# A change to a kernel

A Trainium2 kernel in raw Bass. Each change is traced through the code before it is run; then its result is given, and at the end why.

## The inputs

From the reference program:

~~~python
kernel_name = 'mk_decoder_preln_d1_seqx_r4_4e9f67'
~~~

The reference program's inputs, by name, type and shape:

~~~text
x: float32 [32, 256, 256]
ctx_1024: float32 [32, 256, 256]
fside_Bx16xSxS2_0: float32 [32, 16, 256, 256]
fside_SxS2_0: float32 [256, 256]
mask_BxS2_bf0: bool [32, 256]
L0_attn_Wq: float32 [1024, 256]
L0_attn_Wk: float32 [128, 256]
L0_attn_Wv: float32 [128, 256]
L0_attn_Wo: float32 [256, 1024]
L0_xattn_Wq: float32 [256, 256]
L0_xattn_bq: float32 [256]
L0_xattn_Wk: float32 [256, 256]
L0_xattn_bk: float32 [256]
L0_xattn_Wv: float32 [256, 256]
L0_xattn_bv: float32 [256]
L0_xattn_Wo: float32 [256, 256]
L0_xattn_bo: float32 [256]
L0_ffn_gate_w: float32 [8, 256]
L0_ffn_lb_bias: float32 [8]
L0_ffn_w1: float32 [8, 256, 256]
L0_ffn_w2: float32 [8, 256, 256]
L0_ffn_cfc: float32 [256, 256]
L0_ffn_cproj: float32 [256, 256]
~~~

## The kernel

This version passes the check below. Parts that the changes do not touch are left out, as marked.

~~~python
from contextlib import ExitStack
import concourse.bass as bass
from concourse import mybir
F32 = mybir.dt.float32
F16 = mybir.dt.float16
U32 = mybir.dt.uint32
U8 = mybir.dt.uint8
ALU = mybir.AluOpType
ACT = mybir.ActivationFunctionType
AX = mybir.AxisListType
P = 128
BATCHES, T, D = 32, 256, 256
CT = T // P
CD = D // P
AH, AD = 8, 128
BH, BD = 16, 16
NE = 8
NX = NE + 1
HID = 256
PAIRS = BH // 2
DEPTH = 4
RING = 4
SLOTS = 4
W_UP = 64.0
R_UP = 4.0
H_UP = R_UP * R_UP
MASKED = -3.0e38
EPS = 1e-5
A_SCALE = 1.0 / float(AD) ** 0.5
B_HALF = 0.5 / float(BD) ** 0.5
# ... lines 31 to 41 left out
NW = GT0 + CD * NE
ID0, TRI0, PE0, PC0, IO0 = 0, P, P + 256, P + 512, P + 513
NC = IO0 + NE
STAGE = 1024
def order(text):
    entries = [entry.replace("@", ":").split(":") for entry in text.split()]
    return [(step, int(arg), int(lag)) for step, arg, lag in entries]
ORDERS = {name: order(text) for name, text in dict(
# ... lines 50 to 60 left out
    scalar="""
        b_s:14@4 w_split:6@2 a_q:0@2 b_p:14@4 b_kv:0@3 w_split:7@2 w_split:8@2 b_s:15@4 b_p:15@4 a_q:1@2 a_s:0@2
        a_n:0@2 a_s:1@2 a_pt:0@2 a_n:1@2 a_q:2@2 a_s:2@2 c_sq:8@5 a_pt:1@2 w_split:9@2 a_s:3@2 b_v:0@3 b_o:0@4
        a_n:2@2 a_q:3@2 a_n:3@2 a_pv:0@2 a_s:4@2 a_s:5@2 a_pt:2@2 a_pv:1@2 w_split:10@2 a_n:4@2 b_s:0@3 c_ln:0@4
        b_p:0@3 a_pt:3@2 c_T:0@4 a_n:5@2 b_s:1@3 a_pv:2@2 b_p:1@3 w_split:11@2 c_f1:0@4 a_pt:4@2 c_sq:0@4
        b_s:2@3 c_f1:1@4 b_p:2@3 c_gate:0@4 c_sq:1@4 a_s:6@2 c_f1:2@4 b_s:3@3 a_pv:3@2 b_p:3@3 c_sq:2@4 c_f1:3@4
        a_s:7@2 b_s:4@3 a_pt:5@2 b_p:4@3 c_f1:4@4 a_n:6@2 b_s:5@3 a_pv:4@2 b_p:5@3 c_sq:3@4 a_pt:6@2 b_s:6@3
        c_f1:5@4 b_p:6@3 c_sq:4@4 a_n:7@2 a_pv:5@2 w_split:12@2 b_s:7@3 a_pt:7@2 b_p:7@3 a_pv:6@2 c_sq:5@4
        w_split:13@2 c_f1:6@4 b_s:8@3 w_split:14@2 w_split:15@2 a_pv:7@2 b_p:8@3 c_f1:7@4 b_s:9@3 b_p:9@3
        c_sq:6@4 w_split:3@0 b_s:10@3 b_p:10@3 a_ln:0@1 b_s:11@3 b_p:11@3 a_T:0@1 c_f1:8@4 w_split:4@1 b_s:12@3
        b_ln:0@2 b_p:12@3 c_sq:7@4 b_T:0@2 b_s:13@3 a_kv:0@1 b_p:13@3 b_q:0@2 w_split:5@1""",
    vector="""
        a_pv:1@3 b_s:1@4 a_s:6@3 w_split:10@3 b_p:0@4 c_T:0@5 a_pt:3@3 b_s:2@4 a_pv:2@3 b_p:1@4 b_s:3@4
        c_gate:0@5 c_gate:1@5 c_gate:2@5 a_s:7@3 c_gate:3@5 c_gate:4@5 c_gate:5@5 b_p:2@4 c_gate:6@5 a_pt:4@3
        w_split:11@3 c_gate:7@5 b_s:4@4 c_f2:0@5 c_gate:8@5 c_gate:9@5 b_p:3@4 c_gate:10@5 c_gate:11@5 a_r:6@3
        a_pv:3@3 b_s:5@4 c_gate:12@5 c_f2:1@5 a_r:7@3 a_pt:5@3 b_p:4@4 b_s:6@4 a_pv:4@3 b_p:5@4 c_f2:2@5
        a_pt:6@3 b_s:7@4 b_p:6@4 b_s:8@4 a_pv:5@3 w_split:12@3 c_f2:3@5 a_pt:7@3 w_split:13@3 b_p:7@4
        w_split:14@3 w_split:15@3 a_pv:6@3 b_s:9@4 a_pv:7@3 b_p:8@4 a_ln:0@2 b_s:10@4 b_p:9@4 c_f2:4@5 a_ln:1@2
        w_split:3@2 b_p:10@4 a_wo:0@3 b_s:11@4 b_ln:0@3 b_s:12@4 b_ln:1@3 b_p:11@4 c_f2:5@5 b_s:13@4 a_T:0@2
        b_p:12@4 b_T:0@3 b_mask:0@3 w_split:4@2 a_kv:0@2 b_s:14@4 w_split:5@2 b_p:13@4 a_q:0@2 w_split:6@2
        b_s:15@4 b_p:14@4 a_q:1@2 a_s:0@2 b_r:0@4 b_p:15@4 c_f2:6@5 a_r:0@2 a_s:1@2 b_kv:0@3 a_q:2@2 a_r:1@2
        a_s:2@2 a_pt:0@2 w_split:7@2 a_s:3@2 a_r:2@2 c_f2:7@5 b_n:0@4 a_q:3@2 a_pt:1@2 b_o:0@4 a_s:4@2 a_r:3@2
        w_split:8@2 c_f2:8@5 a_s:5@2 a_pv:0@2 b_wo:0@4 a_r:4@2 w_split:9@2 c_ln:0@4 a_r:5@2 c_ln:1@4 b_s:0@3
        a_pt:2@2""",
    tensor="""
        b_s:1@4 a_pt:3@3 c_T:0@5 b_s:2@4 a_pv:2@3 a_s:7@3 c_f1:0@5 a_pt:4@3 b_s:3@4 c_gate:0@5 c_f1:1@5 a_pv:3@3
        b_s:4@4 b_pv:0@4 c_f1:2@5 c_f2:0@5 c_f1:3@5 b_s:5@4 a_pt:5@3 c_f2:1@5 c_f1:4@5 b_s:6@4 a_pv:4@3 c_f2:2@5
        b_pv:1@4 b_pv:2@4 a_pt:6@3 c_f1:5@5 b_s:7@4 a_pv:5@3 b_pv:3@4 c_f2:3@5 b_s:8@4 c_f1:6@5 a_pt:7@3 b_s:9@4
        a_pv:6@3 b_pv:4@4 c_f2:4@5 a_pv:7@3 c_f1:7@5 b_s:10@4 a_wo:0@3 b_s:11@4 b_pv:5@4 c_f2:5@5 b_s:12@4
        a_T:0@2 c_f1:8@5 b_pv:6@4 b_s:13@4 b_pv:7@4 c_f2:6@5 b_s:14@4 b_T:0@3 a_kv:0@2 b_pv:8@4 b_q:0@3 a_q:0@2
        b_pv:9@4 b_s:15@4 b_kv:0@3 a_q:1@2 b_pv:10@4 b_pv:11@4 a_s:0@2 b_kv:1@3 b_pv:12@4 a_s:1@2 b_pv:13@4
        a_q:2@2 a_pt:0@2 a_s:2@2 c_f2:7@5 a_s:3@2 a_pt:1@2 b_pv:14@4 b_pv:15@4 a_q:3@2 b_o:0@4 a_s:4@2 a_pv:0@2
        c_f2:8@5 a_s:5@2 b_wo:0@4 a_pt:2@2 a_pv:1@2 a_s:6@2 b_s:0@3""",
).items()}
LAGS = 6
def after(batch, per_batch, n):
    if isinstance(batch, int):
        return max(batch * per_batch + n, 0)
    return batch * per_batch + n
N_PIECES = (NW + STAGE - 1) // STAGE
A_PIECES = -(-XQ0 // STAGE)
def build(nc, x_d, ctx_d, bias_d, mask_d, pad_d, wpair_d, cst_d, bq_d, bk_d, bv_d, bo_d, lb_d, stk_d, out_d):
    with ExitStack() as ctx:
        def sb(name, shape, dt=F32):
            return ctx.enter_context(nc.sbuf_tensor(name, shape, dt))
        def bank(name):
            return ctx.enter_context(nc.psum_tensor(name, [P, 512], F32))
        def sem(name):
            return ctx.enter_context(nc.semaphore(name))
# ... lines 110 to 116 left out
        iota = cst[:, IO0:IO0 + NE]
# ... lines 118 to 125 left out
        lb = sb("lb", [P, NE])
# ... lines 127 to 178 left out
        b_o = sb("b_out", [P, CT, D])
        b_oh = sb("b_oT_hi", [P, CD, T], F16)
        b_ol = sb("b_oT_lo", [P, CD, T], F16)
        c_r = sb("c_relu", [P, 2, 2 * T])
        c_h = sb("c_hidden", [P, 2 * T])
        c_hh = sb("c_hidden_hi", [P, 2, 2 * T], F16)
        c_hl = sb("c_hidden_lo", [P, 2, 2 * T], F16)
        g_lg = sb("g_logits", [P, CT, NE])
        g_sel = sb("g_biased", [P, CT, NE])
        g_top = sb("g_top", [P, CT, 8])
        g_idx = sb("g_idx", [P, CT, 8], U32)
        g_idf = sb("g_idx_f", [P, CT, 2])
        g_m1 = sb("g_mask1", [P, CT, NE])
        g_m2 = sb("g_mask2", [P, CT, NE])
        g_ex = sb("g_exp", [P, CT, NE])
        g_e1 = sb("g_exp1", [P, CT, NE])
        g_sg = sb("g_sigmoid", [P, CT, NE])
        g_w = sb("g_w", [P, CT, NE])
        g_s = sb("g_sum", [P, CT])
        g_s1 = sb("g_sum1", [P, CT])
        g_si = sb("g_inv", [P, CT])
        g_we = sb("g_weights", [P, CT, NE])
        ps_as, ps_apt, ps_am = bank("ps_a_scores"), bank("ps_a_probsT"), bank("ps_a_misc")
        ps_bs, ps_bp, ps_bm = bank("ps_b_scores"), bank("ps_b_probs"), bank("ps_b_misc")
        ps_c1, ps_c2 = bank("ps_c_hidden"), bank("ps_c_out")
        ln_bank = {"a": ps_am, "b": ps_c1, "c": ps_c1}
        s_cst = sem("consts_loaded")
        s_stage = [sem(f"stage_loaded{n}") for n in range(SLOTS)]
        s_hi, s_lo, s_fix = sem("w_hi_ready"), sem("w_lo_ready"), sem("pool_setup_ready")
        s_bias = [sem(f"bias_loaded{n}") for n in range(SLOTS)]
        s_xln, s_xres, s_ctx = sem("x_ln_loaded"), sem("x_res_loaded"), sem("ctx_loaded")
        s_out = sem("out_stored")
# ... lines 211 to 237 left out
        b_s_ps, b_t_ok, b_e_ok = sem("b_scores_in_psum"), sem("b_neg_scores_ready"), sem("b_exp_ready")
        b_i_ok = sem("b_inv_ready")
        b_ph_ok, b_p_ok = sem("b_probs_hi_ready"), sem("b_probs_hi_lo_ready")
        b_pT_ok = [sem(f"b_probsT_loaded{n}") for n in range(RING)]
        b_pv_ps, b_of_ok, b_oT_ps = sem("b_pv_in_psum"), sem("b_out_ready"), sem("b_oT_in_psum")
        b_oh_ok, b_o_ok = sem("b_oT_hi_ready"), sem("b_oT_ready")
        b_res_ok, b_wo_ps, x2_ok = sem("x1_bo_ready"), sem("b_wo_in_psum"), sem("x2_ready")
        c_g_ps, c_gd, c_ex = sem("c_logits_in_psum"), sem("c_gate_steps"), sem("c_gate_exp")
        c_f1_ps, c_r_ok, c_sq_ok = sem("c_hidden_in_psum"), sem("c_relu_ready"), sem("c_square_ready")
        c_hh_ok, c_h_ok = sem("c_hidden_hi_ready"), sem("c_hidden_ready")
        c_f2_ps, c_a_ok = sem("c_out_in_psum"), sem("c_acc_ready")
        s_carry = sem("carrier")
        GATE_STEPS = 19
        pieces = [(n * STAGE, min(NW, (n + 1) * STAGE)) for n in range(N_PIECES)]
        N_CONST = 7
        FIX = 7
        STACK = 16 * 8
        def carry_waits(eng):
            eng.sem_inc(s_carry, 1)
        def stage_count(n):
            return 16 * (n // SLOTS + 1)
        def walk(engine, steps, i):
            for name, arg, lag in ORDERS[engine]:
                if isinstance(i, int):
                    if 0 <= i - lag < BATCHES:
                        steps[name](i - lag, arg)
                else:
                    steps[name](i if lag == 0 else i - lag, arg)
        def iterations(eng, engine, steps):
            for i in range(BATCHES + LAGS):
                walk(engine, steps, i)
        block = ctx.enter_context(nc.Block())
        @block.sync
        def _(sp):
# ... lines 272 to 276 left out
            sp.dma_start(bo[:, :], bo_d).then_inc(s_cst, 16)
            sp.dma_start(lb[:, :], lb_d).then_inc(s_cst, 16)
            sp.dma_start(half_mask[:, :], mask_d).then_inc(s_cst, 16)
            sp.dma_start(ctx_f[:, :, :], ctx_d[0]).then_inc(s_ctx, 16)
# ... lines 281 to 290 left out
            def a_ln(b, _):
                sp.wait_ge(b_res_ok, after(b, 1, 0))
                sp.wait_ge(s_xn["b"], after(b, 2, 0))
                sp.dma_start(x1[:, :, :], x_d[b]).then_inc(s_xres, 16)
            def a_T(b, _):
                sp.wait_ge(s_lnT["a"], after(b, 1, 1))
                if not (isinstance(b, int) and b == BATCHES - 1):
                    sp.dma_start(x_ln[:, :, :], x_d[b + 1]).then_inc(s_xln, 16)
            def b_load(b, p):
                sp.wait_ge(b_t_ok, after(b, BH, 2 * p + 2))
                q = p + SLOTS
                if q < PAIRS:
                    sp.dma_start(bias[:, p % SLOTS, :], bias_d[b * PAIRS + q]).then_inc(s_bias[p % SLOTS], 16)
                elif not (isinstance(b, int) and b == BATCHES - 1):
                    sp.dma_start(bias[:, p % SLOTS, :], bias_d[b * PAIRS + q]).then_inc(s_bias[p % SLOTS], 16)
            def b_split_q(b, _):
                if not (isinstance(b, int) and b == BATCHES - 1):
                    sp.wait_ge(b_cl, after(b, 1, 1))
                    sp.dma_start(ctx_f[:, :, :], ctx_d[b + 1]).then_inc(s_ctx, 16)
            def b_store_k(b, _):
                sp.wait_ge(b_kl_ok, after(b, 1, 1))
                carry_waits(sp)
                sp.wait_ge(b_kst_ok, after(b, STACK, 0))
                sp.dma_start(stk_d[1].rearrange("r m p t -> p r m t"), b_k2[:, :, :, :]).then_inc(b_k_dram, 16)
            def b_store_q(b, _):
                sp.wait_ge(b_ql_ok, after(b, 1, 1))
                carry_waits(sp)
                sp.wait_ge(b_qst_ok, after(b, STACK, 0))
                sp.dma_start(stk_d[0].rearrange("r m p t -> p r m t"), b_q2[:, :, :, :]).then_inc(b_q_dram, 16)
            def stacked(kind, part, head):
                return stk_d[kind, part].rearrange("m (p h d) t -> h d (m p) t", h=2, d=BD)[head]
            def b_stack_k(b, _):
                sp.wait_ge(b_k_dram, after(b, 16, 16))
                carry_waits(sp)
                sp.wait_ge(b_s_ps, after(b, BH, 0))
                for head, k in enumerate((k_even, k_odd)):
                    for r in range(4):
                        at = 64 * head + BD * r
                        sp.dma_start(k[at:at + BD, :, :],
                                     stacked(1, r % 2, head)).then_inc(b_kst_ok, 16)
            def b_stack_q(b, _):
                sp.wait_ge(b_q_dram, after(b, 16, 16))
                carry_waits(sp)
                sp.wait_ge(b_s_ps, after(b, BH, 0))
                for head in range(2):
                    for r in range(4):
                        at = 64 * head + BD * r
                        sp.dma_start(q_stack[at:at + BD, :, :],
                                     stacked(0, r // 2, head)).then_inc(b_qst_ok, 16)
            def b_pT_load(b, j):
                head = b * BH + j
                sp.wait_ge(b_p_ok, head + 1)
                sp.wait_ge(b_pv_ps, max(head + 1 - RING, 0))
                sp.dma_start_transpose(b_pT[:, head % RING, :, :, :, :].rearrange("p c r s t -> p (c r s) t"),
                                       b_p2[:, j % DEPTH, :, :, :].rearrange("p c r t -> p (c r t)")).then_inc(
                                           b_pT_ok[head % RING], 16)
            def b_mask_row(b, _):
                if not (isinstance(b, int) and b == BATCHES - 1):
                    sp.wait_ge(b_m_ok, after(b, 1, 1))
                    sp.dma_start(pad[:, :], pad_d[b + 1]).then_inc(s_pad, 16)
            def c_f2(b, e):
                if e == NX - 1:
                    sp.wait_ge(c_a_ok, after(b, NX, NX))
                    sp.dma_start(out_d[b], acc[:, :, :]).then_inc(s_out, 16)
# ... lines 355 to 359 left out
        def _(gp):
# ... lines 361 to 365 left out
            gp.wait_ge(s_cst, 16 * N_CONST)
            gp.tensor_scalar(half_mask[:, :], half_mask[:, :], 0.5, None, ALU.mult).then_inc(s_fix, 1)
            gp.tensor_scalar(bq_half[:, :], bq[:, :], B_HALF, None, ALU.mult).then_inc(s_fix, 1)
            gp.wait_ge(s_fix, FIX)
            def ln_rstd(st):
                def step(b, _):
                    L = ln[st]
                    gp.wait_ge(s_var[st], after(b, 2, 2))
                    gp.tensor_tensor(L["ve"][:, :], L["mv"][:, :, 1], eps[:, :], ALU.add).then_inc(s_ve[st], 1)
                    gp.tensor_tensor(L["nmean"][:, :], zeros[:, 0:CT], L["mv"][:, :, 0],
                                     ALU.subtract).then_inc(s_ve[st], 1)
# ... lines 377 to 379 left out
                    gp.wait_ge(s_rstd[st], after(b, 1, 1))
                    gp.tensor_tensor(L["nmr"][:, :], L["nmean"][:, :], L["rstd"][:, :], ALU.mult).then_inc(s_nmr[st], 1)
                return step
            def a_kv(b, _):
                gp.wait_ge(a_kh_ok, after(b, 1, 1))
                gp.wait_ge(a_s_ps, after(b, AH, 0))
                gp.tensor_tensor(a_kl[:, :], a_k[:, :], a_kh[:, :], ALU.subtract).then_inc(a_kl_ok, 1)
            def a_q_lo(b, r):
                gp.wait_ge(a_qh_ok, after(b, 4, r + 1))
                gp.wait_ge(a_s_ps, after(b, AH, 2 * r + 2 - AH))
                gp.tensor_tensor(a_ql[:, 2 * r:2 * r + 2, :], a_q[:, r % 2, :, :], a_qh[:, 2 * r:2 * r + 2, :],
                                 ALU.subtract).then_inc(a_ql_ok, 1)
            def b_kv(b, _):
                gp.wait_ge(s_ctx, after(b, 16, 16))
                gp.wait_ge(b_v_ps, after(b, 1, 0))
                for m in range(CD):
                    last = gp.tensor_tensor(ctx_h[:, m, :], ctx_f[:, m, :], zeros[:, :], ALU.add)
                last.then_inc(b_ch, 1)
                gp.wait_ge(b_ch, after(b, 1, 1))
                gp.tensor_tensor(ctx_l[:, :, :], ctx_f[:, :, :], ctx_h[:, :, :], ALU.subtract).then_inc(b_cl, 1)
            def b_split_k(b, _):
                gp.wait_ge(b_kh_ok, after(b, 2, 2))
                gp.wait_ge(b_kf_ok, after(b, 2, 2))
                gp.wait_ge(b_k_dram, after(b, 16, 0))
                gp.tensor_tensor(b_k2[:, 1, :, :], b_kf[:, :, :], b_k2[:, 0, :, :], ALU.subtract).then_inc(b_kl_ok, 1)
            def b_split_q(b, _):
                gp.wait_ge(b_qh_ok, after(b, 2, 2))
                gp.wait_ge(b_qf_ok, after(b, 2, 2))
                gp.wait_ge(b_q_dram, after(b, 16, 0))
                gp.tensor_tensor(b_q2[:, 1, :, :], b_qf[:, :, :], b_q2[:, 0, :, :], ALU.subtract).then_inc(b_ql_ok, 1)
            def b_v_lo(b, _):
                gp.wait_ge(b_vh_ok, after(b, 1, 1))
                gp.wait_ge(b_pv_ps, after(b, BH, 0))
                gp.tensor_tensor(b_vl[:, :, :], b_vf[:, :, :], b_vh[:, :, :], ALU.subtract).then_inc(b_vl_ok, 1)
            def b_comb(b, j):
                p = j // 2
                slot = p % SLOTS
                if j == 0:
                    gp.wait_ge(b_m_ok, after(b, 1, 1))
                if j % 2 == 0:
                    gp.wait_ge(s_bias[slot], after(b, 32, 16 * (p // SLOTS + 1)))
                part = bias[:, slot, (j % 2) * 512:(j % 2) * 512 + 512]
                gp.tensor_tensor(part, part, b_mask[:, :], ALU.add).then_inc(b_c_ok, 1)
            def b_res(b, _):
                gp.wait_ge(x1_ok, after(b, 1, 1))
                gp.wait_ge(x2_ok, after(b, 1, 0))
                for c in range(CT):
                    last = gp.tensor_tensor(x1_bo[:, c, :], x1[:, c, :], bo[:, :], ALU.add)
                last.then_inc(b_res_ok, 1)
            def c_f1(b, e):
                gp.wait_ge(c_r_ok, after(b, NX, e + 1))
                gp.wait_ge(c_h_ok, after(b, NX, e))
                gp.tensor_tensor(c_h[:, :], c_r[:, e % 2, :], c_r[:, e % 2, :], ALU.mult).then_inc(c_sq_ok, 1)
            def c_lo(b, e):
                u = e % 2
                gp.wait_ge(c_sq_ok, after(b, NX, e + 1))
                gp.wait_ge(c_hh_ok, after(b, NX, e + 1))
                gp.wait_ge(c_f2_ps, after(b, NX, e - 1))
                gp.tensor_tensor(c_hl[:, u, :], c_h[:, :], c_hh[:, u, :], ALU.subtract).then_inc(c_h_ok, 1)
# ... lines 439 to 443 left out
        def _(act):
            def w_hi(n):
                a, z = pieces[n]
                act.wait_ge(s_stage[n % SLOTS], stage_count(n))
                act.activation(wh[:, a:z], bias[:, n % SLOTS, 0:z - a], ACT.Copy, scale=W_UP).then_inc(s_hi, 1)
            def w_split(b, n):
                if isinstance(b, int) and b == 0:
                    w_hi(n)
# ... lines 452 to 455 left out
            def ln_xn(st, x):
                def step(b, _):
                    L = ln[st]
                    act.wait_ge(s_nmr[st], after(b, 1, 1))
                    act.wait_ge(s_lnT[st], after(b, 1, 0))
                    for c in range(CT):
                        act.activation(L["xn"][:, c, :], x[:, c, :], ACT.Identity, bias=L["nmr"][:, c:c + 1],
                                       scale=L["rstd"][:, c:c + 1]).then_inc(s_xn[st], 1)
                return step
            def ln_hi(st, free_sem, per_batch):
                def step(b, _):
                    L = ln[st]
                    act.wait_ge(s_lnT[st], after(b, 1, 1))
                    act.wait_ge(free_sem, after(b, per_batch, 0))
                    act.activation(L["hi"][:, :, :], ln_bank[st][:, :].rearrange("p (k t) -> p k t", k=CD),
                                   ACT.Copy).then_inc(s_xh[st], 1)
                return step
            def a_kv(b, _):
                act.wait_ge(a_kv_ps, after(b, 1, 1))
                act.wait_ge(a_kl_ok, after(b, 1, 0))
                act.activation(a_k[:, :], ps_am[:, 0:T], ACT.Identity, bias=pe_first, scale=1.0 / W_UP).then_inc(a_kv_ok, 1)
                act.wait_ge(a_pv_ps, after(b, AH, 0))
                act.activation(a_vh[:, :, :], ps_am[:, T:2 * T].rearrange("p (c d) -> p c d", c=CT), ACT.Copy,
                               scale=1.0 / W_UP).then_inc(a_kv_ok, 1)
                act.wait_ge(a_kv_ok, after(b, 2, 1))
                act.wait_ge(a_s_ps, after(b, AH, 0))
                act.activation(a_kh[:, :], a_k[:, :], ACT.Copy).then_inc(a_kh_ok, 1)
            def a_q_hi(b, r):
                act.wait_ge(a_q_ok, after(b, 4, r + 1))
                act.wait_ge(a_s_ps, after(b, AH, 2 * r + 2 - AH))
                act.activation(a_qh[:, 2 * r:2 * r + 2, :], a_q[:, r % 2, :, :], ACT.Copy).then_inc(a_qh_ok, 1)
            def a_s(b, h):
                u, d = h % 2, h % DEPTH
                act.wait_ge(a_t_ok, after(b, AH, h + 1))
                act.wait_ge(a_pt_ps, after(b, AH, h - DEPTH + 1))
                act.activation(a_p[:, d, 0:128], a_t[:, u, 0:128], ACT.Exp, bias=a_mx[:, u, 0:1], scale=-1.0,
                               accum_out=a_sum[:, d, 0:1])
                act.activation(a_p[:, d, 128:384], a_t[:, u, 128:384], ACT.Exp, bias=a_mx[:, u, 1:2], scale=-1.0,
                               accum_out=a_sum[:, d, 1:2]).then_inc(a_e_ok, 1)
            def a_n(b, h):
                u = h % DEPTH
                act.wait_ge(a_i_ok, after(b, AH, h + 1))
                act.activation(a_p[:, u, 0:128], a_p[:, u, 0:128], ACT.Copy, scale=a_inv[:, u, 0:1])
                act.activation(a_p[:, u, 128:384], a_p[:, u, 128:384], ACT.Copy,
                               scale=a_inv[:, u, 1:2]).then_inc(a_n_ok, 1)
            def a_pt(b, h):
                act.wait_ge(a_pt_ps, after(b, AH, h + 1))
                act.wait_ge(a_pv_ps, after(b, AH, h - 1))
                act.activation(a_pTh[:, h % 2, :], ps_apt[:, 0:384], ACT.Copy).then_inc(a_pth_ok, 1)
            def a_pv(b, h):
                act.wait_ge(a_pv_ps, after(b, AH, h + 1))
                act.wait_ge(a_wo_ps, after(b, 1, 0))
                act.activation(a_oh[:, h, :], ps_am[:, 0:T], ACT.Copy).then_inc(a_oh_ok, 1)
            def b_kv(b, _):
                act.wait_ge(b_k_ps, after(b, 1, 1))
                act.wait_ge(b_kl_ok, after(b, 1, 0))
                act.wait_ge(b_k_dram, after(b, 16, 0))
                for m in range(CD):
                    act.activation(b_k2[:, 0, m, :], ps_c1[:, m * T:(m + 1) * T], ACT.Identity, bias=bk[:, m:m + 1],
                                   scale=1.0 / W_UP).then_inc(b_kh_ok, 1)
                for m in range(CD):
                    act.activation(b_kf[:, m, :], ps_c1[:, m * T:(m + 1) * T], ACT.Identity, bias=bk[:, m:m + 1],
                                   scale=1.0 / W_UP).then_inc(b_kf_ok, 1)
            def b_q(b, _):
                act.wait_ge(b_q_ps, after(b, 1, 1))
                act.wait_ge(b_ql_ok, after(b, 1, 0))
                act.wait_ge(b_q_dram, after(b, 16, 0))
                for m in range(CD):
                    act.activation(b_q2[:, 0, m, :], ps_c1[:, m * T:(m + 1) * T], ACT.Identity, bias=bq_half[:, m:m + 1],
                                   scale=B_HALF / W_UP).then_inc(b_qh_ok, 1)
                for m in range(CD):
                    act.activation(b_qf[:, m, :], ps_c1[:, m * T:(m + 1) * T], ACT.Identity, bias=bq_half[:, m:m + 1],
                                   scale=B_HALF / W_UP).then_inc(b_qf_ok, 1)
            def b_v_hi(b, _):
                act.wait_ge(b_vf_ok, after(b, 1, 1))
                act.wait_ge(b_pv_ps, after(b, BH, 0))
                act.activation(b_vh[:, :, :], b_vf[:, :, :], ACT.Copy).then_inc(b_vh_ok, 1)
            def b_s(b, j):
                u = j % 2
                act.wait_ge(b_t_ok, after(b, BH, j + 1))
                act.wait_ge(b_p_ok, after(b, BH, j))
                if j == 0:
                    act.wait_ge(b_i_ok, after(b, 1, 0))
                act.activation(ps_bp[:, 0:T], b_t[:, u, 0, :], ACT.Exp, bias=b_mx[:, u, 0:1], scale=-1.0,
                               accum_out=b_sum[:, 0, j:j + 1])
                act.activation(ps_bp[:, T:2 * T], b_t[:, u, 1, :], ACT.Exp, bias=b_mx[:, u, 1:2], scale=-1.0,
                               accum_out=b_sum[:, 1, j:j + 1]).then_inc(b_e_ok, 1)
            def b_p_hi(b, j):
                act.wait_ge(b_e_ok, after(b, BH, j + 1))
                free = b * BH + j - DEPTH
                if free >= 0:
                    act.wait_ge(b_pT_ok[free % RING], 16 * (free // RING + 1))
                act.activation(b_p2[:, j % DEPTH, :, 0, :], ps_bp[:, :].rearrange("p (c t) -> p c t", c=CT),
                               ACT.Copy).then_inc(b_ph_ok, 1)
            def b_o_hi(b, _):
                act.wait_ge(b_oT_ps, after(b, 1, 1))
                act.wait_ge(b_wo_ps, after(b, 1, 0))
                act.activation(b_oh[:, :, :], ps_bm[:, :].rearrange("p (m t) -> p m t", m=CD),
                               ACT.Copy).then_inc(b_oh_ok, 1)
            def c_gate(b, _):
                act.wait_ge(c_gd, after(b, GATE_STEPS, 1))
                act.wait_ge(c_gd, after(b, GATE_STEPS, 0))
                act.activation(g_ex[:, :, :], g_lg[:, :, :], ACT.Exp, scale=-1.0).then_inc(c_ex, 1)
            def c_f1(b, e):
                act.wait_ge(c_f1_ps, after(b, NX, e + 1))
                act.wait_ge(c_sq_ok, after(b, NX, e - 1))
                act.wait_ge(c_hh_ok, after(b, NX, e - 1))
                act.activation(c_r[:, e % 2, :], ps_c1[:, :], ACT.Relu, scale=R_UP / W_UP).then_inc(c_r_ok, 1)
            def c_sq(b, e):
                act.wait_ge(c_r_ok, after(b, NX, e + 1))
                act.wait_ge(c_f2_ps, after(b, NX, e - 1))
                act.activation(c_hh[:, e % 2, :], c_r[:, e % 2, :], ACT.Square).then_inc(c_hh_ok, 1)
# ... lines 568 to 573 left out
        def _(dve):
            def w_lo(n):
                dve.wait_ge(s_hi, n + 1)
                a, z = pieces[n]
                dve.scalar_tensor_tensor(out=wl[:, a:z], in0=bias[:, n % SLOTS, 0:z - a], scalar=W_UP,
                                         in1=wh[:, a:z], op0=ALU.mult, op1=ALU.subtract).then_inc(s_lo, 1)
            def w_split(b, n):
                if isinstance(b, int) and b == 0:
                    w_lo(n)
# ... lines 583 to 587 left out
            def ln_parts(st, x, x_ok, x_count):
                def step(b, part):
                    L = ln[st]
# ... lines 591 to 601 left out
            def ln_lo(st):
                def step(b, _):
                    L = ln[st]
                    dve.wait_ge(s_xh[st], after(b, 1, 1))
                    dve.tensor_tensor(L["lo"][:, :, :], ln_bank[st][:, :].rearrange("p (k t) -> p k t", k=CD),
                                      L["hi"][:, :, :], ALU.subtract).then_inc(s_xl[st], 1)
                return step
            def a_wo(b, _):
                dve.wait_ge(a_wo_ps, after(b, 1, 1))
                dve.wait_ge(s_xres, after(b, 16, 16))
                dve.scalar_tensor_tensor(out=x1[:, :, :], in0=ps_am[:, :].rearrange("p (c d) -> p c d", c=CT),
                                         scalar=1.0 / W_UP, in1=x1[:, :, :], op0=ALU.mult,
                                         op1=ALU.add).then_inc(x1_ok, 1)
            def a_kv(b, _):
                dve.wait_ge(a_kv_ok, after(b, 2, 2))
                dve.wait_ge(a_pv_ps, after(b, AH, 0))
                dve.scalar_tensor_tensor(out=a_vl[:, :, :], in0=ps_am[:, T:2 * T].rearrange("p (c d) -> p c d", c=CT),
                                         scalar=1.0 / W_UP, in1=a_vh[:, :, :], op0=ALU.mult,
                                         op1=ALU.subtract).then_inc(a_vl_ok, 1)
            def a_pt(b, h):
                dve.wait_ge(a_pth_ok, after(b, AH, h + 1))
                dve.wait_ge(a_pv_ps, after(b, AH, h - 1))
                dve.tensor_tensor(a_pTl[:, h % 2, :], ps_apt[:, 0:384], a_pTh[:, h % 2, :],
                                  ALU.subtract).then_inc(a_pt_ok, 1)
            def a_pv(b, h):
                dve.wait_ge(a_oh_ok, after(b, AH, h + 1))
                dve.wait_ge(a_wo_ps, after(b, 1, 0))
                dve.tensor_tensor(a_ol[:, h, :], ps_am[:, 0:T], a_oh[:, h, :], ALU.subtract).then_inc(a_o_ok, 1)
            def a_qp(b, r):
                dve.wait_ge(a_q_ps, after(b, 4, r + 1))
                dve.wait_ge(a_ql_ok, after(b, 4, r - 1))
                for n in range(2):
                    last = dve.scalar_tensor_tensor(out=a_q[:, r % 2, n, :], in0=ps_am[:, n * T:(n + 1) * T],
                                                    scalar=1.0 / W_UP, in1=pe_t, op0=ALU.mult, op1=ALU.add)
                last.then_inc(a_q_ok, 1)
            def a_s(b, h):
                u = h % 2
                dve.wait_ge(a_s_ps, after(b, AH, h + 1))
                dve.wait_ge(a_e_ok, after(b, AH, h - 1))
                carry_waits(dve)
                dve.tensor_tensor_reduce(out=a_t[:, u, 0:128], in0=ps_as[:, 0:128], in1=tri[:, 128:256], scale=-A_SCALE,
                                         scalar=3.0e38, op0=ALU.add, op1=ALU.min, accum_out=a_mx[:, u, 0:1])
                dve.tensor_tensor_reduce(out=a_t[:, u, 128:384], in0=ps_as[:, 128:384], in1=tri, scale=-A_SCALE,
                                         scalar=3.0e38, op0=ALU.add, op1=ALU.min,
                                         accum_out=a_mx[:, u, 1:2]).then_inc(a_t_ok, 1)
            def a_r(b, h):
                u = h % DEPTH
                dve.wait_ge(a_e_ok, after(b, AH, h + 1))
                dve.reciprocal(a_inv[:, u, :], a_sum[:, u, :]).then_inc(a_i_ok, 1)
            def b_kv(b, _):
                dve.wait_ge(b_v_ps, after(b, 1, 1))
                dve.wait_ge(b_vl_ok, after(b, 1, 0))
                for c in range(CT):
                    last = dve.scalar_tensor_tensor(out=b_vf[:, c, :], in0=ps_c1[:, c * D:(c + 1) * D], scalar=1.0 / W_UP,
                                                    in1=bv[:, :], op0=ALU.mult, op1=ALU.add)
                last.then_inc(b_vf_ok, 1)
            def b_mask_row(b, _):
                dve.wait_ge(s_pad, after(b, 16, 16))
                dve.wait_ge(b_c_ok, after(b, BH, 0))
                for c in range(CT):
                    last = dve.scalar_tensor_tensor(out=b_mask[:, c * T:(c + 1) * T], in0=pad[:, :].bitcast(U8),
                                                    scalar=MASKED,
                                                    in1=half_mask[:, c * T:(c + 1) * T], op0=ALU.mult, op1=ALU.add)
                last.then_inc(b_m_ok, 1)
# ... lines 666 to 678 left out
            def b_p_lo(b, j):
                dve.wait_ge(b_ph_ok, after(b, BH, j + 1))
                dve.tensor_tensor(b_p2[:, j % DEPTH, :, 1, :], ps_bp[:, :].rearrange("p (c t) -> p c t", c=CT),
                                  b_p2[:, j % DEPTH, :, 0, :], ALU.subtract).then_inc(b_p_ok, 1)
            def b_r(b, _):
                dve.wait_ge(b_e_ok, after(b, BH, BH))
                dve.wait_ge(b_of_ok, after(b, 1, 0))
                dve.reciprocal(b_inv[:, :, :], b_sum[:, :, :]).then_inc(b_i_ok, 1)
            def b_n(b, _):
                dve.wait_ge(b_pv_ps, after(b, BH, BH))
                dve.wait_ge(b_i_ok, after(b, 1, 1))
                dve.wait_ge(b_oT_ps, after(b, 1, 0))
                dve.tensor_tensor(b_o[:, :, :].rearrange("p c (h d) -> p (c h) d", d=BD),
                                  ps_bm[:, :].rearrange("p (g d) -> p g d", d=BD),
                                  b_inv[:, :, :].rearrange("p c h -> p (c h)").unsqueeze(2).to_broadcast([P, CT * BH, BD]),
                                  ALU.mult).then_inc(b_of_ok, 1)
            def b_o_lo(b, _):
                dve.wait_ge(b_oh_ok, after(b, 1, 1))
                dve.wait_ge(b_wo_ps, after(b, 1, 0))
                dve.tensor_tensor(b_ol[:, :, :], ps_bm[:, :].rearrange("p (m t) -> p m t", m=CD),
                                  b_oh[:, :, :], ALU.subtract).then_inc(b_o_ok, 1)
            def b_wo(b, _):
                dve.wait_ge(b_wo_ps, after(b, 1, 1))
                dve.wait_ge(b_res_ok, after(b, 1, 1))
                dve.wait_ge(c_a_ok, after(b, NX, 0))
                dve.scalar_tensor_tensor(out=x2[:, :, :], in0=ps_bm[:, :].rearrange("p (c d) -> p c d", c=CT),
                                         scalar=1.0 / W_UP, in1=x1_bo[:, :, :], op0=ALU.mult,
                                         op1=ALU.add).then_inc(x2_ok, 1)
            def c_gate(b, part):
                G = GATE_STEPS
                if part == 0:
                    dve.wait_ge(c_g_ps, after(b, 1, 1))
                    dve.wait_ge(c_gd, after(b, G, 0))
                    dve.tensor_scalar(g_lg[:, :, :], ps_c2[:, 0:CT * NE].rearrange("p (c e) -> p c e", c=CT),
                                      1.0 / W_UP, None, ALU.mult).then_inc(c_gd, 1)
                elif part == 1:
                    dve.wait_ge(c_gd, after(b, G, 1))
                    for c in range(CT):
                        dve.tensor_tensor(g_sel[:, c, :], g_lg[:, c, :], lb[:, :], ALU.add).then_inc(c_gd, 1)
                elif part == 2:
                    dve.wait_ge(c_gd, after(b, G, 3))
                    carry_waits(dve)
                    for c in range(CT):
                        dve.max(g_top[:, c, :], g_sel[:, c, :]).then_inc(c_gd, 1)
                elif part == 3:
                    dve.wait_ge(c_gd, after(b, G, 5))
                    carry_waits(dve)
                    for c in range(CT):
                        dve.max_index(g_idx[:, c, :], g_top[:, c, :], g_sel[:, c, :]).then_inc(c_gd, 1)
                elif part == 4:
                    dve.wait_ge(c_ex, after(b, 1, 1))
                    dve.tensor_scalar(g_e1[:, :, :], g_ex[:, :, :], 1.0, None, ALU.add).then_inc(c_gd, 1)
                elif part == 5:
                    dve.wait_ge(c_gd, after(b, G, 8))
                    dve.tensor_copy(g_idf[:, :, :], g_idx[:, :, 0:2]).then_inc(c_gd, 1)
                    dve.reciprocal(g_sg[:, :, :], g_e1[:, :, :]).then_inc(c_gd, 1)
                elif part == 6:
                    dve.wait_ge(c_gd, after(b, G, 10))
                    for c in range(CT):
                        dve.tensor_scalar(g_m1[:, c, :], iota, g_idf[:, c, 0:1], None,
                                          ALU.is_equal).then_inc(c_gd, 1)
                elif part == 7:
                    dve.wait_ge(c_gd, after(b, G, 12))
                    for c in range(CT):
                        dve.scalar_tensor_tensor(out=g_m2[:, c, :], in0=iota, scalar=g_idf[:, c, 1:2],
                                                 in1=g_m1[:, c, :], op0=ALU.is_equal, op1=ALU.add).then_inc(c_gd, 1)
                elif part == 8:
                    dve.wait_ge(c_gd, after(b, G, 14))
                    dve.tensor_tensor(g_w[:, :, :], g_m2[:, :, :], g_sg[:, :, :], ALU.mult).then_inc(c_gd, 1)
                elif part == 9:
                    dve.wait_ge(c_gd, after(b, G, 15))
                    dve.reduce_sum(g_s[:, :], g_w[:, :, :], axis=AX.X).then_inc(c_gd, 1)
                elif part == 10:
                    dve.wait_ge(c_gd, after(b, G, 16))
                    dve.tensor_scalar(g_s1[:, :], g_s[:, :], 1e-6, None, ALU.add).then_inc(c_gd, 1)
                elif part == 11:
                    dve.wait_ge(c_gd, after(b, G, 17))
                    dve.reciprocal(g_si[:, :], g_s1[:, :]).then_inc(c_gd, 1)
                else:
                    dve.wait_ge(c_gd, after(b, G, 18))
                    for c in range(CT):
                        last = dve.tensor_scalar(g_we[:, c, :], g_w[:, c, :], g_si[:, c:c + 1], 1.0 / (W_UP * H_UP),
                                                 ALU.mult, ALU.mult)
                    last.then_inc(c_gd, 1)
            def c_f2(b, e):
                dve.wait_ge(c_f2_ps, after(b, NX, e + 1))
                if e == 0:
                    dve.wait_ge(s_out, after(b, 16, 0))
                    dve.scalar_tensor_tensor(out=acc[:, :, :], in0=ps_c2[:, :].rearrange("p (c d) -> p c d", c=CT),
                                             scalar=1.0 / (W_UP * H_UP), in1=x2[:, :, :], op0=ALU.mult,
                                             op1=ALU.add).then_inc(c_a_ok, 1)
                    return
                dve.wait_ge(c_a_ok, after(b, NX, e))
                if e == 1:
                    dve.wait_ge(c_gd, after(b, GATE_STEPS, GATE_STEPS))
                for c in range(CT):
                    last = dve.scalar_tensor_tensor(out=acc[:, c, :], in0=ps_c2[:, c * D:(c + 1) * D],
                                                    scalar=g_we[:, c, e - 1:e], in1=acc[:, c, :],
                                                    op0=ALU.mult, op1=ALU.add)
                last.then_inc(c_a_ok, 1)
# ... lines 779 to 785 left out
        def _(pe):
# ... lines 787 to 789 left out
            def weights(b, end):
                if isinstance(b, int) and b == 0:
                    pe.wait_ge(s_lo, (end + STAGE - 1) // STAGE)
            def pair_product(out, stat, mov, full=False, chunks=CD):
                parts = [("h", "h"), ("h", "l"), ("l", "h")] + ([("l", "l")] if full else [])
                for k in range(chunks):
                    for n, (s, m) in enumerate(parts):
                        last = pe.matmul(out, stat(s, k), mov(m, k), start=(k == 0 and n == 0),
                                         stop=(k == chunks - 1 and n == len(parts) - 1))
                return last
            def w(part, at, width):
                return (wh if part == "h" else wl)[:, at:at + width]
            def tokens(st):
                L = ln[st]
                return lambda part, k, c0=0, n=T: (L["hi"] if part == "h" else L["lo"])[:, k, c0:c0 + n]
            def context(part, k, c0=0, n=T):
                return (ctx_h if part == "h" else ctx_l)[:, k, c0:c0 + n]
            def ln_T(st):
                def step(b, _):
                    L = ln[st]
# ... lines 810 to 824 left out
            def a_kv(b, _):
                pe.wait_ge(s_xl["a"], after(b, 1, 1))
                pair_product(ps_am[:, 0:T], lambda s, k: w(s, WK0 + k * AD, AD), lambda m, k: ta(m, k))
                for c in range(CT):
                    last = pair_product(ps_am[:, T + c * AD:T + (c + 1) * AD], lambda s, k: ta(s, k, c * P, P),
                                        lambda m, k: w(m, WV0 + k * AD, AD))
                last.then_inc(a_kv_ps, 1)
            def a_qp(b, r):
                if r == 0:
                    pe.wait_ge(a_vl_ok, after(b, 1, 1))
                else:
                    pe.wait_ge(a_q_ok, after(b, 4, r))
                for n in range(2):
                    h = 2 * r + n
                    last = pair_product(ps_am[:, n * T:(n + 1) * T],
                                        lambda s, k: w(s, WQ0 + k * AH * AD + h * AD, AD), lambda m, k: ta(m, k))
                last.then_inc(a_q_ps, 1)
            def a_s(b, h):
                if h == 0:
                    pe.wait_ge(a_kl_ok, after(b, 1, 1))
                pe.wait_ge(a_ql_ok, after(b, 4, h // 2 + 1))
                pe.wait_ge(a_t_ok, after(b, AH, h))
                for out, q0, keys in [(ps_as[:, 0:128], 0, P), (ps_as[:, 128:384], P, T)]:
                    for n, (q, k) in enumerate([(a_qh, a_kh), (a_qh, a_kl), (a_ql, a_kh)]):
                        last = pe.matmul(out, q[:, h, q0:q0 + P], k[:, 0:keys], start=(n == 0), stop=(n == 2))
                last.then_inc(a_s_ps, 1)
            def a_pt(b, h):
                u = h % DEPTH
                pe.wait_ge(a_n_ok, after(b, AH, h + 1))
                pe.wait_ge(a_pt_ok, after(b, AH, h))
                pe.transpose(ps_apt[:, 0:128], a_p[:, u, 0:128], ident)
                pe.transpose(ps_apt[:, 128:256], a_p[:, u, 128:256], ident)
                pe.transpose(ps_apt[:, 256:384], a_p[:, u, 256:384], ident).then_inc(a_pt_ps, 1)
            def a_pv(b, h):
                u = h % 2
                pe.wait_ge(a_pt_ok, after(b, AH, h + 1))
# ... lines 861 to 868 left out
            def a_wo(b, _):
                weights(b, XO0)
                pe.wait_ge(a_o_ok, after(b, AH, AH))
                for c in range(CT):
                    last = pair_product(ps_am[:, c * D:(c + 1) * D],
                                        lambda s, h: (a_oh if s == "h" else a_ol)[:, h, c * P:(c + 1) * P],
                                        lambda m, h: w(m, WO0 + h * D, D), chunks=AH)
                last.then_inc(a_wo_ps, 1)
            def b_kv(b, part):
                weights(b, WO0)
                pe.wait_ge(b_cl, b + 1)
# ... lines 880 to 891 left out
            def b_q(b, _):
                weights(b, XK0)
                pe.wait_ge(s_xl["b"], after(b, 1, 1))
                for m in range(CD):
                    last = pair_product(ps_c1[:, m * T:(m + 1) * T], lambda s, k: w(s, XQ0 + k * D + m * P, P),
                                        lambda mm, k: tb(mm, k))
                last.then_inc(b_q_ps, 1)
            def b_s(b, j):
                if j == 0:
                    pe.wait_ge(b_qst_ok, after(b, STACK, STACK))
                    pe.wait_ge(b_kst_ok, after(b, STACK, STACK))
                pe.wait_ge(b_t_ok, after(b, BH, j))
                k = k_even if j % 2 == 0 else k_odd
                for c in range(CT):
                    last = pe.matmul(ps_bs[:, c * T:(c + 1) * T], q_stack[:, j // 2, c * P:(c + 1) * P], k[:, j // 2, :],
                                     start=True, stop=True)
                last.then_inc(b_s_ps, 1)
# ... lines 909 to 922 left out
            def b_o_T(b, _):
                pe.wait_ge(b_of_ok, after(b, 1, 1))
                for m in range(CD):
                    for c in range(CT):
                        last = pe.transpose(ps_bm[:, m * T + c * P:m * T + (c + 1) * P], b_o[:, c, m * P:(m + 1) * P], ident)
                last.then_inc(b_oT_ps, 1)
            def b_wo(b, _):
                weights(b, W10)
                pe.wait_ge(b_o_ok, after(b, 1, 1))
                for c in range(CT):
                    last = pair_product(ps_bm[:, c * D:(c + 1) * D],
                                        lambda s, g: (b_oh if s == "h" else b_ol)[:, g, c * P:(c + 1) * P],
                                        lambda m, g: w(m, XO0 + g * D, D))
                last.then_inc(b_wo_ps, 1)
            def c_gate(b, _):
                weights(b, NW)
                pe.wait_ge(s_xl["c"], after(b, 1, 1))
                pe.wait_ge(c_a_ok, after(b, NX, 0))
                for c in range(CT):
                    last = pair_product(ps_c2[:, c * NE:(c + 1) * NE], lambda s, k: tc(s, k, c * P, P),
                                        lambda m, k: w(m, GT0 + k * NE, NE), full=True)
                last.then_inc(c_g_ps, 1)
            def c_f1(b, e):
                weights(b, W10 + (e + 1) * CD * HID)
                if e == 0:
                    pe.wait_ge(s_xl["c"], after(b, 1, 1))
                else:
                    pe.wait_ge(c_r_ok, after(b, NX, e))
                for m in range(2):
                    last = pair_product(ps_c1[:, m * T:(m + 1) * T],
                                        lambda s, k: w(s, W10 + (e * CD + k) * HID + m * P, P), lambda mm, k: tc(mm, k))
                last.then_inc(c_f1_ps, 1)
            def c_f2(b, e):
                weights(b, W20 + (e + 1) * 2 * D)
                pe.wait_ge(c_h_ok, after(b, NX, e + 1))
                if e == 0:
                    pe.wait_ge(c_gd, after(b, GATE_STEPS, 1))
                else:
                    pe.wait_ge(c_a_ok, after(b, NX, e))
                for c in range(CT):
                    last = pair_product(ps_c2[:, c * D:(c + 1) * D],
                                        lambda s, m: (c_hh if s == "h" else c_hl)[:, e % 2,
                                                                                  m * T + c * P:m * T + (c + 1) * P],
                                        lambda mm, m: w(mm, W20 + (e * 2 + m) * D, D))
                last.then_inc(c_f2_ps, 1)
            iterations(pe, "tensor", dict(a_T=ln_T("a"), b_T=ln_T("b"), c_T=ln_T("c"),
                                a_kv=a_kv, a_q=a_qp, a_s=a_s, a_pt=a_pt, a_pv=a_pv, a_wo=a_wo, b_kv=b_kv, b_q=b_q,
                                b_s=b_s, b_pv=b_pv, b_o=b_o_T, b_wo=b_wo, c_gate=c_gate, c_f1=c_f1,
                                c_f2=c_f2))
def constants():
    import numpy as np
# ... lines 974 to 986 left out
def kernel(**inputs):
# ... lines 988 to 991 left out
    def chunks(m):
        return m.reshape(-1, P, m.shape[1]).transpose(1, 0, 2).reshape(P, -1)
# ... lines 994 to 1000 left out
    def rows(m):
        return m.reshape(-1, CT, P, m.shape[-1]).transpose(0, 2, 1, 3)
# ... lines 1003 to 1020 left out
    args = [nc.dram_tensor(k, v.shape, mybir.dt.from_np(v.dtype), kind="ExternalInput").ap() for k, v in arrays.items()]
    args.append(nc.dram_tensor("qk_scratch", (2, 2, CD, P, T), F16, kind="Internal").ap())
    args.append(nc.dram_tensor("out_x", (BATCHES, P, CT, D), F32, kind="ExternalOutput").ap())
# ... lines 1024 to 1028 left out
~~~

## The check

Each version is built for the chip and then run in the instruction-level simulator with its race detector on. The run must end, and the outputs must be finite and agree with the reference within bounds. A version can fail by a data race, a semaphore race, a deadlock, NaN or inf, wrong values, a read of memory that it has not written, or a refusal by the build. The simulator fills memory that was never written with NaN and refuses most reads of bytes that still belong to an earlier tile. The race detector takes semaphore waits and drains, with what follows from them, as order. Queue order serves between TensorE's matmuls and transposes, except in the row-tile case below; on another engine it does not order a compute instruction's write after an earlier compute instruction's read, whatever the distance. It also counts as data races, when nothing orders them, two engines on one PSUM bank and 32-partition quadrant, reads included; two matmuls from different row tiles of one tiling mode into one bank and quadrant; and two Pool instructions in which different Q7 cores both read or both write the same 16 partitions, the cores being counted from each operand's start partition. A wait on an engine's compute instruction covers its earlier compute instructions. Most reads of SBUF or PSUM bytes last written under another tensor's name are refused, padding included.

## Change 1, to the kernel above

~~~diff
--- before.py
+++ after.py
@@ -72,8 +72,8 @@
     vector="""
         a_pv:1@3 b_s:1@4 a_s:6@3 w_split:10@3 b_p:0@4 c_T:0@5 a_pt:3@3 b_s:2@4 a_pv:2@3 b_p:1@4 b_s:3@4
         c_gate:0@5 c_gate:1@5 c_gate:2@5 a_s:7@3 c_gate:3@5 c_gate:4@5 c_gate:5@5 b_p:2@4 c_gate:6@5 a_pt:4@3
-        w_split:11@3 c_gate:7@5 b_s:4@4 c_f2:0@5 c_gate:8@5 c_gate:9@5 b_p:3@4 c_gate:10@5 c_gate:11@5 a_r:6@3
-        a_pv:3@3 b_s:5@4 c_gate:12@5 c_f2:1@5 a_r:7@3 a_pt:5@3 b_p:4@4 b_s:6@4 a_pv:4@3 b_p:5@4 c_f2:2@5
+        w_split:11@3 c_gate:7@5 c_gate:8@5 c_gate:9@5 c_gate:10@5 c_gate:11@5 c_gate:12@5 b_s:4@4    b_p:3@4   a_r:6@3
+        a_pv:3@3 b_s:5@4  c_f2:0@5 c_f2:1@5 a_r:7@3 a_pt:5@3 b_p:4@4 b_s:6@4 a_pv:4@3 b_p:5@4 c_f2:2@5
         a_pt:6@3 b_s:7@4 b_p:6@4 b_s:8@4 a_pv:5@3 w_split:12@3 c_f2:3@5 a_pt:7@3 w_split:13@3 b_p:7@4
         w_split:14@3 w_split:15@3 a_pv:6@3 b_s:9@4 a_pv:7@3 b_p:8@4 a_ln:0@2 b_s:10@4 b_p:9@4 c_f2:4@5 a_ln:1@2
         w_split:3@2 b_p:10@4 a_wo:0@3 b_s:11@4 b_ln:0@3 b_s:12@4 b_ln:1@3 b_p:11@4 c_f2:5@5 b_s:13@4 a_T:0@2
@@ -188,14 +188,9 @@
         g_top = sb("g_top", [P, CT, 8])
         g_idx = sb("g_idx", [P, CT, 8], U32)
         g_idf = sb("g_idx_f", [P, CT, 2])
-        g_m1 = sb("g_mask1", [P, CT, NE])
-        g_m2 = sb("g_mask2", [P, CT, NE])
         g_ex = sb("g_exp", [P, CT, NE])
-        g_e1 = sb("g_exp1", [P, CT, NE])
         g_sg = sb("g_sigmoid", [P, CT, NE])
-        g_w = sb("g_w", [P, CT, NE])
         g_s = sb("g_sum", [P, CT])
-        g_s1 = sb("g_sum1", [P, CT])
         g_si = sb("g_inv", [P, CT])
         g_we = sb("g_weights", [P, CT, NE])
         ps_as, ps_apt, ps_am = bank("ps_a_scores"), bank("ps_a_probsT"), bank("ps_a_misc")
@@ -247,7 +242,7 @@
         c_hh_ok, c_h_ok = sem("c_hidden_hi_ready"), sem("c_hidden_ready")
         c_f2_ps, c_a_ok = sem("c_out_in_psum"), sem("c_acc_ready")
         s_carry = sem("carrier")
-        GATE_STEPS = 19
+        GATE_STEPS = 18
         pieces = [(n * STAGE, min(NW, (n + 1) * STAGE)) for n in range(N_PIECES)]
         N_CONST = 7
         FIX = 7
@@ -706,58 +701,61 @@
                                          op1=ALU.add).then_inc(x2_ok, 1)
             def c_gate(b, part):
                 G = GATE_STEPS
+                logits, exp1, first, both, chosen = [
+                    ps_c2[:, n * CT * NE:(n + 1) * CT * NE].rearrange("p (c e) -> p c e", c=CT) for n in range(5)]
+                total = ps_c2[:, 5 * CT * NE:5 * CT * NE + CT]
                 if part == 0:
                     dve.wait_ge(c_g_ps, after(b, 1, 1))
                     dve.wait_ge(c_gd, after(b, G, 0))
-                    dve.tensor_scalar(g_lg[:, :, :], ps_c2[:, 0:CT * NE].rearrange("p (c e) -> p c e", c=CT),
+                    dve.tensor_scalar(g_lg[:, :, :], logits,
                                       1.0 / W_UP, None, ALU.mult).then_inc(c_gd, 1)
                 elif part == 1:
-                    dve.wait_ge(c_gd, after(b, G, 1))
-                    for c in range(CT):
-                        dve.tensor_tensor(g_sel[:, c, :], g_lg[:, c, :], lb[:, :], ALU.add).then_inc(c_gd, 1)
+                    dve.wait_ge(c_gd, after(b, G, 0))
+                    dve.scalar_tensor_tensor(out=g_sel[:, :, :], in0=logits, scalar=1.0 / W_UP,
+                                             in1=lb[:, None, :].to_broadcast([P, CT, NE]), op0=ALU.mult,
+                                             op1=ALU.add).then_inc(c_gd, 1)
                 elif part == 2:
-                    dve.wait_ge(c_gd, after(b, G, 3))
+                    dve.wait_ge(c_gd, after(b, G, 2))
                     carry_waits(dve)
                     for c in range(CT):
                         dve.max(g_top[:, c, :], g_sel[:, c, :]).then_inc(c_gd, 1)
                 elif part == 3:
-                    dve.wait_ge(c_gd, after(b, G, 5))
+                    dve.wait_ge(c_gd, after(b, G, 4))
                     carry_waits(dve)
                     for c in range(CT):
                         dve.max_index(g_idx[:, c, :], g_top[:, c, :], g_sel[:, c, :]).then_inc(c_gd, 1)
                 elif part == 4:
                     dve.wait_ge(c_ex, after(b, 1, 1))
-                    dve.tensor_scalar(g_e1[:, :, :], g_ex[:, :, :], 1.0, None, ALU.add).then_inc(c_gd, 1)
+                    dve.tensor_scalar(exp1, g_ex[:, :, :], 1.0, None, ALU.add).then_inc(c_gd, 1)
                 elif part == 5:
-                    dve.wait_ge(c_gd, after(b, G, 8))
+                    dve.wait_ge(c_gd, after(b, G, 7))
                     dve.tensor_copy(g_idf[:, :, :], g_idx[:, :, 0:2]).then_inc(c_gd, 1)
-                    dve.reciprocal(g_sg[:, :, :], g_e1[:, :, :]).then_inc(c_gd, 1)
+                    dve.reciprocal(g_sg[:, :, :], exp1).then_inc(c_gd, 1)
                 elif part == 6:
-                    dve.wait_ge(c_gd, after(b, G, 10))
+                    dve.wait_ge(c_gd, after(b, G, 9))
                     for c in range(CT):
-                        dve.tensor_scalar(g_m1[:, c, :], iota, g_idf[:, c, 0:1], None,
-                                          ALU.is_equal).then_inc(c_gd, 1)
+                        dve.tensor_scalar(first[:, c, :], iota, g_idf[:, c, 0:1], None, ALU.is_equal).then_inc(c_gd, 1)
                 elif part == 7:
-                    dve.wait_ge(c_gd, after(b, G, 12))
+                    dve.wait_ge(c_gd, after(b, G, 11))
                     for c in range(CT):
-                        dve.scalar_tensor_tensor(out=g_m2[:, c, :], in0=iota, scalar=g_idf[:, c, 1:2],
-                                                 in1=g_m1[:, c, :], op0=ALU.is_equal, op1=ALU.add).then_inc(c_gd, 1)
+                        dve.scalar_tensor_tensor(out=both[:, c, :], in0=iota, scalar=g_idf[:, c, 1:2],
+                                                 in1=first[:, c, :], op0=ALU.is_equal, op1=ALU.add).then_inc(c_gd, 1)
                 elif part == 8:
+                    dve.wait_ge(c_gd, after(b, G, 13))
+                    dve.tensor_tensor(chosen, both, g_sg[:, :, :], ALU.mult).then_inc(c_gd, 1)
+                elif part == 9:
                     dve.wait_ge(c_gd, after(b, G, 14))
-                    dve.tensor_tensor(g_w[:, :, :], g_m2[:, :, :], g_sg[:, :, :], ALU.mult).then_inc(c_gd, 1)
-                elif part == 9:
+                    dve.reduce_sum(g_s[:, :], chosen, axis=AX.X).then_inc(c_gd, 1)
+                elif part == 10:
                     dve.wait_ge(c_gd, after(b, G, 15))
-                    dve.reduce_sum(g_s[:, :], g_w[:, :, :], axis=AX.X).then_inc(c_gd, 1)
-                elif part == 10:
+                    dve.tensor_scalar(total, g_s[:, :], 1e-6, None, ALU.add).then_inc(c_gd, 1)
+                elif part == 11:
                     dve.wait_ge(c_gd, after(b, G, 16))
-                    dve.tensor_scalar(g_s1[:, :], g_s[:, :], 1e-6, None, ALU.add).then_inc(c_gd, 1)
-                elif part == 11:
+                    dve.reciprocal(g_si[:, :], total).then_inc(c_gd, 1)
+                else:
                     dve.wait_ge(c_gd, after(b, G, 17))
-                    dve.reciprocal(g_si[:, :], g_s1[:, :]).then_inc(c_gd, 1)
-                else:
-                    dve.wait_ge(c_gd, after(b, G, 18))
                     for c in range(CT):
-                        last = dve.tensor_scalar(g_we[:, c, :], g_w[:, c, :], g_si[:, c:c + 1], 1.0 / (W_UP * H_UP),
+                        last = dve.tensor_scalar(g_we[:, c, :], chosen[:, c, :], g_si[:, c:c + 1], 1.0 / (W_UP * H_UP),
                                                  ALU.mult, ALU.mult)
                     last.then_inc(c_gd, 1)
             def c_f2(b, e):
@@ -956,7 +954,7 @@
                 weights(b, W20 + (e + 1) * 2 * D)
                 pe.wait_ge(c_h_ok, after(b, NX, e + 1))
                 if e == 0:
-                    pe.wait_ge(c_gd, after(b, GATE_STEPS, 1))
+                    pe.wait_ge(c_gd, after(b, GATE_STEPS, GATE_STEPS))
                 else:
                     pe.wait_ge(c_a_ok, after(b, NX, e))
                 for c in range(CT):
~~~

### Trace

1. The hunks in order.
 - The `vector` order moves `c_gate:8` to `c_gate:12` up, directly behind `c_gate:7`. It moves `c_f2:0@5` down, behind `b_s:5@4`.
 - SBUF tensors `g_m1`, `g_m2`, `g_e1`, `g_w`, `g_s1` are removed.
 - `GATE_STEPS` goes from 19 to 18.
 - `c_gate` on `dve` places `exp1`, `first`, `both`, `chosen`, `total` in bank `ps_c2`. Part 1 becomes one instruction that reads PSUM logits, and every later `c_gd` threshold drops by one.
 - `pe` `c_f2` at `e == 0` waits for all gate steps rather than 1.

2. Columns. CT*NE is 16, so logits take 0:16, `exp1` 16:32, `first` 32:48, `both` 48:64, `chosen` 64:80 and `total` 80:82. The bank has 512 fp32 columns, so everything fits, and no scratch range overlaps another.

3. Semaphore count for b = 0. Part 0 gives 1 and part 1 gives 2. Part 2 waits 2, gives 4. Part 3 waits 4, gives 6. Part 4 gives 7. Part 5 waits 7, gives 9. Part 6 waits 9, gives 11. Part 7 waits 11, gives 13. Parts 8 to 11 wait 13, 14, 15, 16 and give 14, 15, 16, 17. Part 12 waits 17 and gives 18, with only its `last` incrementing. The total matches `GATE_STEPS`. For b = 1 the first wait is 18, and for b = 31 the last value is 576; `after` scales by the same G on `act` and `pe`.

4. Does each reader wait for its writer on the same engine? The Trainium skill (VectorE) warns that the DRAIN does not make a same-engine read-after-write safe. `g_sel` is written at step 2 and `max` waits 2. `exp1` is step 7 and the reciprocal waits 7. `g_idf` and `g_sg` are steps 8 and 9, and part 6 waits 9. `first` is 10 and 11, and part 7 waits 11. `both` is 12 and 13, and part 8 waits 13. `chosen` is 14, `g_s` 15, `total` 16, `g_si` 17, each waited for in full. The chain has no gap.

5. Part 1 waits only `after(b, G, 0)`, no longer 1. Does it still see its logits? They come from the PE, and part 0 on the same queue already executed `dve.wait_ge(c_g_ps, after(b, 1, 1))`. Part 1 no longer reads `g_lg`. The old `g_sel` readers of batch b-1 are covered by the wait for G*b.

6. Could `act` be misled, since it waits for `c_gd` at G*b + 1 while parts 0 and 1 may both be in flight? Both increments come from DVE. The Trainium skill (PSUM page) calls the VectorE queue strict FIFO, so value G*b + 1 is part 0's, whose output `g_lg` is exactly what `act` reads. A higher value covers it as well. No foreign engine increments `c_gd` in the printed lines.

7. WAR on scratch against the previous batch: part 4 writes `exp1` into columns that `c_f2:8` of b-1 read on DVE. Queue order would not suffice. `c_f2:8` ends with `last.then_inc(c_a_ok, 1)`; `pe` `c_gate` does `pe.wait_ge(c_a_ok, after(b, NX, 0))`, then increments `c_g_ps`, and DVE part 0 waits for that. For b = 1: c_a_ok 9, then c_g_ps 2. Ordered transitively.

8. PE against DVE in the bank afterwards. PE `c_gate` writes before `c_g_ps`. The next PE writer is `c_f2:0`, now behind `pe.wait_ge(c_gd, after(b, GATE_STEPS, GATE_STEPS))`, i.e. 18 for b = 0, and part 12 is the final reader of `chosen`. With the old threshold of 1 this would have collided; the new one closes it. `act` reads `g_lg`, not the bank, and `gp` does not name it. DVE alone owns the bank between those points.

9. Accumulation bits: each `pair_product` in `c_f2` begins with `start=True`, so DVE-written scratch is overwritten by the first matmul. The second column group's start clears bits only after the first group is finished. No stale sum enters.

10. Operand legality. At most one tensor input may be in PSUM. Part 1: logits in PSUM, `lb` in SBUF. Part 7: `iota` SBUF, `first` PSUM. Part 8: `both` PSUM, `g_sg` SBUF. Part 12: `chosen` PSUM with pointer scalar `g_si` in SBUF. Parts 5, 9, 11 have one tensor. All PSUM outputs are fp32. `lb[:, None, :].to_broadcast([P, CT, NE])` gives a zero step in the middle dimension, and partitions remain in dim 0; the kernel already uses `unsqueeze(2).to_broadcast` in `b_n`. Whether the handle takes `None` in the middle is not printed; the result shape matches logits. Every new name is an AP slice of the same tensor `ps_c2`, so no read crosses names.

11. Deadlock from PE's longer wait? PE reaches `c_f2:0` after `c_gate`, `c_f1:1`, `a_pv:3`, `b_s:4`, `b_pv:0`, `c_f1:2`. DVE reaches `c_gate:12` after `b_s:3`, `a_s:7@3`, `b_p:2`, `a_pt:4`. Their producers: PE `b_s:3` and `a_s:7` lie ahead of PE `c_f2:0`; ACT `b_p:2` and `a_pt:4` lie ahead of `c_sq:1`, and the ACT work before them (`c_sq:0`, `c_f1:1`) needs at most PE `c_f1:1` and the previous batch's `c_f2`. Part 4 needs `c_ex`, whose ACT step needs only c_gd 1. Parts 8 to 12 wait on DVE's own steps alone. `w_split:11` acts for batch 0 only, and its position is unchanged.

12. Does moving DVE `c_f2:0` later block? It now waits behind `b_s:4`, `b_p:3`, `a_r:6`, `a_pv:3`, `b_s:5`. `b_p:3` needs ACT `b_p:3`, behind ACT `a_s:6` and `c_f1:2`, which needs PE `c_f1:2`, before PE `c_f2:0`. `b_s:5` needs PE `b_s:5`, before PE `c_f2:1`, the first PE step that needs c_a_ok 1. PE `c_f1:3` between them waits for c_r_ok 3 from ACT `c_f1:2`. ACT `c_sq:2` waits for c_f2_ps 1, from PE `c_f2:0`, which does not need DVE `c_f2:0`. No cycle appears; DVE `b_s` itself is partly left out.

13. Numbers: `g_sel` is still logits/64 plus `lb` in fp32, and masks, sums and the 1e-6 are unchanged. First and last iterations merely drop steps of other batches. The removed tensors have no remaining printed use.

14. Weighing: the riskiest new access is the DVE scratch in `ps_c2` against PE `c_f2:0`, closed by the wait for `GATE_STEPS`; the reuse across batches is closed by `c_a_ok` through `c_g_ps`. The remaining doubt is the middle `None` index. The forecast is a pass.

Verdict before the run: it passes the check (chance of passing: 88 in 100).

### Result

The version passed the check.

## Why change 1 passed

A near version deadlocked:

~~~text
DeadlockException: Deadlock detected!
simulate(): machine quiescent with 30 timeline(s) still parked — deadlock:
  core 0 I-19913: parked on SemWait { wait: SyncWait { sync_type: semaphore, id: 186, ant_name: Some("b_scores_in_psum"), wait_mode: sem_ge_imm, wait_value: Some(22), wait_reg: None }, receive_overhead_ns: 11 }
  core 0 I-259: parked on SemWait { wait: SyncWait { sync_type: semaphore, id: 191, ant_name: Some("b_probs_hi_lo_ready"), wait_mode: sem_ge_imm, wait_value: Some(21), wait_reg: None }, receive_overhead_ns: 0 }
[cut]
~~~

From that version to this one:

~~~diff
--- before.py
+++ after.py
@@ -73,6 +73,6 @@
         a_pv:1@3 b_s:1@4 a_s:6@3 w_split:10@3 b_p:0@4 c_T:0@5 a_pt:3@3 b_s:2@4 a_pv:2@3 b_p:1@4 b_s:3@4
         c_gate:0@5 c_gate:1@5 c_gate:2@5 a_s:7@3 c_gate:3@5 c_gate:4@5 c_gate:5@5 b_p:2@4 c_gate:6@5 a_pt:4@3
-        w_split:11@3 c_gate:7@5 b_s:4@4  c_gate:8@5 c_gate:9@5 b_p:3@4 c_gate:10@5 c_gate:11@5 a_r:6@3
-        a_pv:3@3 b_s:5@4 c_gate:12@5 c_f2:0@5 c_f2:1@5 a_r:7@3 a_pt:5@3 b_p:4@4 b_s:6@4 a_pv:4@3 b_p:5@4 c_f2:2@5
+        w_split:11@3 c_gate:7@5 c_gate:8@5 c_gate:9@5 c_gate:10@5 c_gate:11@5 c_gate:12@5 b_s:4@4    b_p:3@4   a_r:6@3
+        a_pv:3@3 b_s:5@4  c_f2:0@5 c_f2:1@5 a_r:7@3 a_pt:5@3 b_p:4@4 b_s:6@4 a_pv:4@3 b_p:5@4 c_f2:2@5
         a_pt:6@3 b_s:7@4 b_p:6@4 b_s:8@4 a_pv:5@3 w_split:12@3 c_f2:3@5 a_pt:7@3 w_split:13@3 b_p:7@4
         w_split:14@3 w_split:15@3 a_pv:6@3 b_s:9@4 a_pv:7@3 b_p:8@4 a_ln:0@2 b_s:10@4 b_p:9@4 c_f2:4@5 a_ln:1@2
~~~

The rule comes from the code: each engine works through its own list in order, so a wait that stalls an early entry holds back all later ones.

The scratch columns in `ps_c2` force `pe` `c_f2` at `e == 0` to `pe.wait_ge(c_gd, after(b, GATE_STEPS, GATE_STEPS))`. On `tensor`, `c_f2:0@5` precedes `b_s:5@4`. Every `c_gate` part must therefore run on `vector` ahead of `b_s:5@4`. The new order does that by placing `c_gate:12@5` before `b_s:4@4`.

In the near version `c_gate:12@5` stood behind `b_s:5@4`. DVE `b_s:5` then needed PE `b_s:5`, PE was held at `c_f2:0` for step 18, and step 18 lay behind DVE `b_s:5`. The message agrees: `b_scores_in_psum` at 22 is 16 + 5 + 1, batch 1, head 5, beside gate batch 0 at lag 5. `b_probs_hi_lo_ready` at 21 is likely SP's `b_pT_load` for head 20, whose producer `b_p:4@4` is behind `b_s:5@4`; the printed part does not name the engines.

The original kernel also had `c_gate:12@5` after `b_s:5@4`. There PE waited only for `after(b, GATE_STEPS, 1)`, given by part 0 far earlier. DVE `c_f2:0` may follow `b_s:5`, because `c_a_ok` 1 is first needed by PE `c_f2:1`.

On a chip. No chip run of this version is shown, and a pass in the simulator leaves that open.

The trace in hindsight. Step 11 decided it: everything DVE needs before `c_gate:12` has producers ahead of PE `c_f2:0`. Step 12 completed it for the moved `c_f2:0`, though it did not point out that PE `b_s:5` sits behind PE `c_f2:0`, the edge that closed the near version's cycle. Step 8 gave the reason for the longer wait. The recounts hold: 18 steps, 576 after batch 31, scratch ending at column 82, `c_a_ok` 9. The pass settles the doubt in step 10 about `lb[:, None, :]` for this build. Step 12 rested partly on DVE `b_s`, which it called partly left out; in fact no line of it is printed.

To carry over. When a wait is raised to a later step of another engine's chain, list what follows the waiter on its queue and check that the chain's last step does not sit behind a consumer of any of it.
